# A change to a kernel

A Trainium2 kernel in raw Bass. Each change is traced through the code before it is run; then its result is given, and at the end why.

## The inputs

The reference program's inputs, by name, type and shape:

~~~text
x: float32 [4, 256, 256]
fside_BxSxS_0: float32 [4, 256, 256]
cond_512: float32 [4, 64]
L0_cond_w: float32 [256]
L0_cond_u: float32 [256]
L0_ffn_w_router: float32 [256]
L0_ffn_wq: float32 [256, 2048]
L0_ffn_bq: float32 [2048]
L0_ffn_wk: float32 [256, 1024]
L0_ffn_bk: float32 [1024]
L0_ffn_wv: float32 [256, 1024]
L0_ffn_bv: float32 [1024]
L0_ffn_wo: float32 [2048, 256]
L0_ffn_w_gate: float32 [256, 1024]
L0_ffn_w_up: float32 [256, 1024]
L0_ffn_w_down: float32 [1024, 256]
L0_ffn_ln1_w: float32 [256]
L0_ffn_ln2_w: float32 [256]
L1_cond_w: float32 [256]
L1_cond_u: float32 [256]
L1_ffn_gate_w: float32 [256, 64]
L1_ffn_bias: float32 [64]
L1_ffn_w_gate: float32 [64, 256, 96]
L1_ffn_w_up: float32 [64, 256, 96]
L1_ffn_w_down: float32 [64, 96, 256]
L1_ffn_ws_gate: float32 [256, 96]
L1_ffn_ws_up: float32 [256, 96]
L1_ffn_ws_down: float32 [96, 256]
L2_cond_w: float32 [256]
L2_cond_u: float32 [256]
L2_ffn_gate_w: float32 [8, 256]
L2_ffn_w_up: float32 [704, 256]
L2_ffn_w_gate: float32 [704, 256]
L2_ffn_w_down: float32 [256, 704]
L2_ffn_up_A: float32 [8, 16, 256]
L2_ffn_up_B: float32 [8, 704, 16]
L2_ffn_gate_A: float32 [8, 16, 256]
L2_ffn_gate_B: float32 [8, 704, 16]
L2_ffn_down_A: float32 [8, 16, 704]
L2_ffn_down_B: float32 [8, 256, 16]
L3_cond_w: float32 [256]
L3_cond_u: float32 [256]
L3_ffn_w_gating: float32 [2, 256, 1024]
L3_ffn_w_linear: float32 [1024, 256]
~~~

## The kernel

This version passes the check below. Parts that the changes do not touch are left out, as marked.

~~~python
from contextlib import ExitStack
import numpy as np
import concourse.bass as bass
import concourse.mybir as mybir
F32, BF16, U32, I32, I16 = (mybir.dt.float32, mybir.dt.bfloat16, mybir.dt.uint32, mybir.dt.int32, mybir.dt.int16)
ALU = mybir.AluOpType
ACT = mybir.ActivationFunctionType
AX = mybir.AxisListType
P = 128
B, T, C = 4, 256, 256
N = B * T
CT = C // P
NT = N // P
TD = 64
LAYERS = 4
CHUNK = 512
NCH = N // CHUNK
TOP = T // 8
HD, NH, NKV = 128, 16, 8
QK = NH + NKV
F0 = 1024
F0T = F0 // P
PICKED = -3e38
NOWHERE = 3e38
E1, K1, F1, G1, KG1 = 64, 6, 96, 8, 4
CAP = 2 * (2 * 128 * K1 // E1)
SLOTS = E1 * CAP
ST = SLOTS // P
GE = 8
NG = E1 // GE
GS = GE * CAP
GT = GS // P
ROW = C + E1
XRING = 12
LOW = -1e30
E2, R2, H2 = 8, 16, 704
# ... lines 37 to 39 left out
F3T = F3 // P
E4_MIN = 2.0 ** -6
E4_NAN = 2.0 ** 119.15
K_ID, K_IOTA, K_DESC = 0, P, P + N
K_CAUS = K_DESC + N
K_TAB = K_CAUS + P
TABW = 192
K_JM = K_TAB + 2 * TABW
K_BB = K_JM + TOP
K_EM = K_BB + 1
K_W = K_EM + ST * E1
V_W, V_U, V_WR, V_LN1, V_LN2 = 0, 8, 16, 18, 20
V_N = 22
def build(nc, I, out):
    ctx = ExitStack()
    with ctx:
        def sb(name, shape, dt=F32):
            return ctx.enter_context(nc.sbuf_tensor(name, shape, dt))
        sems = {}
        def S(name):
            if name not in sems:
                sems[name] = ctx.enter_context(nc.semaphore(name))
            return sems[name]
        xT, kT, ekT, ekvT, cT = (sb(n, [P, CT, N]) for n in ("xT", "kT", "ekT", "ekvT", "cT"))
        ratio = [sb(f"ratio{i}", [P, CT, N]) for i in range(2)]
        wA, wB, wC, wD = (sb(n, [P, CT, N]) for n in ("wkv_a", "wkv_b", "wkv_c", "wkv_d"))
# ... lines 66 to 72 left out
        AC = 25780
        arena = sb("arena", [P, AC])
        bank = [ctx.enter_context(nc.psum_tensor(f"bank{i}", [P, CHUNK], F32)) for i in range(8)]
        scratch = nc.dram_tensor("token_rows", [N + 1, ROW], F32, kind="Internal").ap()
        slotd = nc.dram_tensor("slot_tokens", [E1, CAP], F32, kind="Internal").ap()
        ident = const[:, K_ID:K_ID + P]
# ... lines 79 to 85 left out
        def at(off, *dims, rows=P):
            n = int(np.prod(dims))
            assert off + n <= AC, (off, dims)
            v = arena[0:rows, off:off + n]
            if len(dims) == 2:
                v = v.rearrange("p (a b) -> p a b", b=dims[1])
            if len(dims) == 3:
                v = v.rearrange("p (a b c) -> p a b c", b=dims[1], c=dims[2])
            return v
# ... lines 95 to 117 left out
        GW = GE * (2 * CT * F1 + C)
# ... lines 119 to 129 left out
        PW = 3 * GT * C // 2
# ... lines 131 to 149 left out
        aup, aga = at(2816, CT, P), at(3072, CT, P)
# ... lines 151 to 153 left out
        o = 10240
        zu, zg = at(o, N), at(o + N, N); lbuf = [at(o + 512 * i, 512) for i in range(8)]; o += 4096
        mt2, cw2 = at(o - 2048, N, rows=2 + 2 * E2), at(o - 1024, N, rows=2)
        m1b, m2b, c1b, c2b = (at(o + N * i, N) for i in range(4)); o += 4 * N
        zu1, zud, zg1, zgd = (at(o + N * i, N) for i in range(4)); o += 4 * N
        lg2, v82, i82, i82f = (at(o + 64 * i, NT, E2) for i in range(4)); o += 256
        oh2 = at(o, NT, 2 + 2 * E2); o += NT * (2 + 2 * E2)
        spread2 = at(2 * GW, 2, P, rows=2 + 2 * E2)
        s2 = at(o, 16, rows=2); gw2 = at(o + 16, CT, E2); o += 32
        wl3 = at(o, F3T * C // 2).bitcast(BF16).rearrange("p (a b) -> p a b", b=C); o += F3T * C // 2
        assert o <= AC, o
        c8 = at(0, N).bitcast(BF16).rearrange("p (a b) -> p a b", a=CT)
        mg3 = at(1024, CT, N)
        tmp3 = at(3072, CT, N)
        o = 10240
        g3 = [at(o + 256 * i, 256).bitcast(BF16) for i in range(2)]; o += 512
        gg3 = [at(o + 256 * i, 256).bitcast(BF16) for i in range(2)]; o += 512
        u3 = [at(o + 256 * i, 256).bitcast(BF16) for i in range(2)]; o += 512
        a3 = at(o, 256).bitcast(BF16); e3 = at(o + 256, 256).bitcast(BF16); b3 = at(o + 512, 256).bitcast(BF16)
        n3 = at(o + 768, 256).bitcast(BF16); o += 1024
        q3 = [at(o + 256 * i, 256).bitcast(BF16) for i in range(3)]; o += 768
        y3 = [at(o + 256 * i, 256).bitcast(BF16) for i in range(2)]; o += 512
        r3 = [at(o + 512 * i, 512) for i in range(2)]; o += 1024
        block = ctx.enter_context(nc.Block())
        def l2bufs(it):
            return lbuf[0], lbuf[1], lbuf[3 + (it % 2)], lbuf[2], lbuf[5 + (it % 2)], lbuf[7]
# ... lines 180 to 201 left out
            def experts(g):
                if g >= 2:
                    sp.wait_ge(S("ffn1_done"), g - 1)
                r = ring[g % 2]
                e = slice(g * GE, (g + 1) * GE)
                sp.dma_start(r["g"], I["w_gate1"][:, e, :]).then_inc(S(f"ring{g % 2}_in"), 16)
                sp.dma_start(r["u"], I["w_up1"][:, e, :]).then_inc(S(f"ring{g % 2}_in"), 16)
                sp.dma_start(r["d"], I["w_down1"][:, e, :]).then_inc(S(f"ring{g % 2}_in"), 16)
# ... lines 210 to 245 left out
        def _(pool):
            steps = [0]
            def step(ins):
                steps[0] += 1
                ins.then_inc(S("pool_step"), 1)
                pool.wait_ge(S("pool_step"), steps[0])
            g = nc.gpsimd
            def wkv_num(l):
                pool.wait_ge(S("num_scans"), l + 1)
                step(g.tensor_tensor(wA[:], wA[:], wB[:], ALU.add))
                step(g.tensor_tensor(wA[:], wA[:], ekvT[:], ALU.subtract))
                pool.wait_ge(S("euk_ready"), l + 1)
                step(g.tensor_tensor(wB[:], wD[:], kT[:], ALU.mult))
                g.tensor_tensor(wA[:], wA[:], wB[:], ALU.add).then_inc(S("num_ready"), 1)
            wkv_num(0)
            wkv_num(1)
            pool.wait_ge(S("scatter0_done"), 4)
            pool.wait_ge(S("x1_ready"), 4)
            g.memset(zrow, 0.0).then_inc(S("zrow_ready"), 1)
            for j in range(2):
                pool.wait_ge(S("shg_ready"), j + 1)
                pool.wait_ge(S("shu_read"), j + 1)
                cc = slice(j * CHUNK, (j + 1) * CHUNK)
                g.tensor_tensor(shh[:, cc], shh[:, cc], shg[:, cc], ALU.mult).then_inc(S("shh_ready"), 1)
            pool.wait_ge(S("toki_ready"), 1)
            pool.wait_ge(S("rows_out"), 48)
            for t in range(ST):
                if t >= XRING:
                    pool.wait_ge(S("xgT_done"), (t - XRING) // GT + 1)
                    pool.wait_ge(S("wslot_ready"), 1)
                g.indirect_dma_start(xg[:, t % XRING, :], None, scratch[:, :],
                                     bass.IndirectOffsetOnAxis(ap=toki[:, t:t + 1].bitcast(U32), axis=0)
                                     ).then_inc(S(f"gather{t // GT % 4}"), 16)
            wkv_num(2)
            wkv_num(3)
            for it in range(NCH * H2T):
                ch, f = divmod(it, H2T)
                fw = H2W[f]
                su, t1, c1, t2, c2, mix = l2bufs(it)
                cc = slice(ch * CHUNK, (ch + 1) * CHUNK)
                pool.wait_ge(S("h2_ready"), 2 * it + 1)
                g.tensor_tensor(c1[0:fw], t1[0:fw], c1b[0:fw, cc], ALU.mult).then_inc(S("ch_ready"), 1)
                pool.wait_ge(S("h2_ready"), 2 * it + 2)
                g.tensor_tensor(c2[0:fw], t2[0:fw], c2b[0:fw, cc], ALU.mult).then_inc(S("ch_ready"), 1)
                pool.wait_ge(S("ch_ready"), 3 * it + 2)
                if it >= 1:
                    pool.wait_ge(S("down2_done"), it)
                g.tensor_tensor(mix[0:fw], c1[0:fw], c2[0:fw], ALU.add).then_inc(S("ch_ready"), 1)
        @block.scalar
        def _(act):
            steps = [0]
            def step(ins):
                steps[0] += 1
                ins.then_inc(S("act_step"), 1)
                act.wait_ge(S("act_step"), steps[0])
            s = nc.scalar
            def euk(l):
                act.wait_ge(S("euk_arg"), l + 1)
                s.activation(wD[:], wD[:], ACT.Exp).then_inc(S("euk_ready"), 1)
            def den_guess(l):
                act.wait_ge(S("den_ready"), l + 1)
                step(s.activation(ratio[l % 2][:], wC[:], ACT.Ln))
                s.activation(ratio[l % 2][:], ratio[l % 2][:], ACT.Exp, scale=-1.0).then_inc(S("guess_ready"), 1)
            def gate(l):
                for ct in range(CT):
                    if l == 0:
                        act.wait_ge(S("x_in"), 16)
                    else:
                        act.wait_ge(S(f"x{l}_ready"), 2 * ct + 2 if l < 3 else 4)
                    s.activation(cT[:, ct, :], xT[:, ct, :], ACT.Sigmoid).then_inc(S("sig_ready"), 1)
            act.wait_ge(S("vecs_in"), 16)
            step(s.activation(dw[:], vecs[:, V_W:V_W + 8], ACT.Exp))
            s.activation(dw[:], dw[:], ACT.Exp, scale=-1.0).then_inc(S("dw_ready"), 1)
            act.wait_ge(S("tsum_ready"), 1)
            s.activation(tf[:], tsum[:], ACT.Exp, scale=-1.0).then_inc(S("tfe_ready"), 1)
            act.wait_ge(S("kc_ready"), 1)
            s.activation(ekT[:], wA[:], ACT.Exp).then_inc(S("ek_ready"), 1)
            euk(0)
            gate(0)
# ... lines 325 to 369 left out
            for g in range(NG):
                for ct in range(CT):
                    act.wait_ge(S("xgT_done"), g + 1)
                    if g >= 2:
                        act.wait_ge(S("gu1_done"), g - 1)
                    s.copy(xgT[g % 2][:, ct, :], bank[6 + ct][:, 0:GS]).then_inc(S("xgT_ready"), 1)
                act.wait_ge(S("gu1_done"), g + 1)
                if g >= 1:
                    act.wait_ge(S("h1_ready"), g)
                s.activation(sg1, bank[4][0:F1, 0:GS], ACT.Silu).then_inc(S("sg1_ready"), 1)
                if g in (2, 5):
                    euk(2 if g == 2 else 3)
                if g in (4, 7):
                    den_guess(2 if g == 4 else 3)
                for ct in range(CT):
                    act.wait_ge(S("ffn1_done"), g + 1)
                    if g >= 1:
                        act.wait_ge(S("outtr_done"), g)
                    s.copy(outT1[:, ct, :], bank[6 + ct][:, 0:GS]).then_inc(S("outT_ready"), 1)
            gate(2)
            act.wait_ge(S("shift2"), 1)
            s.activation(cw2, cw2, ACT.Exp).then_inc(S("exp2"), 1)
            for it in range(NCH * H2T):
                fw = H2W[it % H2T]
                su, t1, c1, t2, c2, mix = l2bufs(it)
                bu = bank[2 * (it % 2)]
                for k in range(2):
                    act.wait_ge(S(("first2_done", "second2_done")[k]), it + 1)
                    if 2 * it + k >= 1:
                        act.wait_ge(S("h2_ready"), 2 * it + k)
                    s.activation(su[0:fw], bu[0:fw, :], ACT.Silu).then_inc(S("silu2"), 1)
            gate(3)
            for it in range(NCH * F3T):
                act.wait_ge(S("gu3_done"), it + 1)
                if it >= 2:
                    act.wait_ge(S("prod3"), it - 1)
                step(s.copy(g3[it % 2], bank[2 * (it % 2)][:]))
                s.copy(u3[it % 2], bank[2 * (it % 2) + 1][:]).then_inc(S("u3_ready"), 1)
                s.activation(gg3[it % 2], g3[it % 2], ACT.Gelu_apprx_tanh).then_inc(S("gelu3"), 1)
                if it % F3T == F3T - 1:
                    for ct in range(CT):
# ... lines 411 to 415 left out
        def _(dve):
            steps = [0]
            def step(ins):
                steps[0] += 1
                ins.then_inc(S("dve_step"), 1)
                dve.wait_ge(S("dve_step"), steps[0])
            v = nc.vector
            def den_scans(l):
                for ct in range(CT):
                    for b in range(B):
                        d = dec[:, 2 * l + ct, b:b + 1].to_broadcast([P, T])
                        x = ekT[:, ct, b * T:(b + 1) * T]
                        v.tensor_tensor_scan(wC[:, ct, b * T:(b + 1) * T], d, x, 0.0, ALU.mult, ALU.add)
                        last = v.tensor_tensor_scan(back(wD, ct, b), d, back(ekT, ct, b), 0.0, ALU.mult, ALU.add)
                step(last)
                step(v.tensor_tensor(wC[:], wC[:], wD[:], ALU.add))
                for ct in range(CT):
                    last = v.tensor_scalar(wD[:, ct, :], kT[:, ct, :], vecs[:, V_U + 2 * l + ct:V_U + 2 * l + ct + 1], 30.0,
                                           ALU.add, ALU.min)
                last.then_inc(S("euk_arg"), 1)
            def back(buf, ct, b):
                return buf[:, ct, b * T:(b + 1) * T][:, ::-1]
            def num_scans(l):
                for ct in range(CT):
                    for b in range(B):
                        d = dec[:, 2 * l + ct, b:b + 1].to_broadcast([P, T])
                        v.tensor_tensor_scan(wA[:, ct, b * T:(b + 1) * T], d, ekvT[:, ct, b * T:(b + 1) * T], 0.0, ALU.mult, ALU.add)
                        last = v.tensor_tensor_scan(back(wB, ct, b), d, back(ekvT, ct, b), 0.0, ALU.mult, ALU.add)
                last.then_inc(S("num_scans"), 1)
            def den(l):
                step(v.tensor_tensor(wC[:], wC[:], ekT[:], ALU.subtract))
                dve.wait_ge(S("euk_ready"), l + 1)
                step(v.tensor_tensor(wC[:], wC[:], wD[:], ALU.add))
                v.tensor_scalar(wC[:], wC[:], 1e-8, None, ALU.max).then_inc(S("den_ready"), 1)
            def newton(l):
                y = ratio[l % 2][:]
                dve.wait_ge(S("guess_ready"), l + 1)
                step(v.tensor_tensor(wC[:], wC[:], y, ALU.mult))
                step(v.scalar_tensor_tensor(wC[:], wC[:], -2.0, y, ALU.add, ALU.mult))
            def quotient(l):
                dve.wait_ge(S("num_ready"), l + 1)
                for b in range(B):
                    last = v.scalar_tensor_tensor(ratio[l % 2][:, :, b * T:(b + 1) * T], wA[:, :, b * T:(b + 1) * T],
                                                  nosc[:, b:b + 1], wC[:, :, b * T:(b + 1) * T], ALU.mult, ALU.mult)
                last.then_inc(S("ratio_ready"), 1)
                dve.wait_ge(S("ratio_ready"), l + 1)
            def cond(l):
                for ct in range(CT):
                    dve.wait_ge(S("sig_ready"), 2 * l + ct + 1)
                    v.tensor_tensor(cT[:, ct, :], cT[:, ct, :], ratio[l % 2][:, ct, :], ALU.mult).then_inc(S("c_ready"), 1)
# ... lines 466 to 511 left out
            def sumsq(x, c):
                step(v.tensor_tensor(sq, x, x, ALU.mult))
                step(v.reduce_sum(col0[:, c:c + 1], sq, AX.X))
                v.tensor_scalar(col0[:, c:c + 1], col0[:, c:c + 1], 1.0 / C, 1e-6, ALU.mult, ALU.add).then_inc(S("ssq0"), 1)
# ... lines 516 to 644 left out
            def slot_weights(h):
                for t in range(4):
                    dve.wait_ge(S(f"gather{t}"), 16 * GT * (h + 1))
                if h == 0:
                    dve.wait_ge(S("shdown_done"), 1)
                step(v.tensor_tensor(wsel, xg[:, :, C:ROW], emask[:, h * XRING:(h + 1) * XRING, :], ALU.mult))
                v.reduce_sum(wslot[:, h * XRING:(h + 1) * XRING], wsel, AX.X).then_inc(S("wslot_ready"), 1)
                dve.wait_ge(S("wslot_ready"), h + 1)
            slot_weights(0)
            for g in range(NG):
# ... lines 655 to 660 left out
                if g >= 2:
                    dve.wait_ge(S("scat1_done"), (g - 1) * GT)
                for t in range(GT):
                    i = g * GT + t
                    v.tensor_scalar(st1[g % 2][:, t, :], iota, tokf[:, i:i + 1], None, ALU.is_equal).then_inc(S("st1_ready"), 1)
                dve.wait_ge(S("outtr_done"), g + 1)
                for t0, t1_, bk in ((0, 2, 4), (2, 3, 5)):
                    n = t1_ - t0
                    i = g * GT + t0
                    v.tensor_tensor(outw[:, t0:t1_, :], bank[bk][:, 0:n * C].rearrange("p (a c) -> p a c", a=n),
                                    wslot[:, i:i + n].unsqueeze(2).to_broadcast([P, n, C]), ALU.mult).then_inc(S("out1_ready"), 1)
                dve.wait_ge(S("out1_ready"), 2 * g + 2)
                for s_ in range(2):
                    step(v.tensor_copy(part1[g % 2][:, s_, :, :], outw))
                    step(v.tensor_tensor(outw, outw, part1[g % 2][:, s_, :, :], ALU.subtract))
                v.tensor_copy(part1[g % 2][:, 2, :, :], outw).then_inc(S("part1_ready"), 1)
                dve.wait_ge(S("part1_ready"), g + 1)
                if g == 1:
                    den_scans(2)
                if g == 2:
                    num_scans(2)
                if g == 3:
                    den(2)
                if g == 4:
                    newton(2)
                    quotient(2)
                    den_scans(3)
                if g == 5:
                    num_scans(3)
                if g == 6:
                    den(3)
            for i in range(4):
                ct, ch = divmod(i, 2)
                if i == 0:
                    dve.wait_ge(S("scat1_done"), ST)
                xx = xT[:, ct, ch * CHUNK:(ch + 1) * CHUNK]
                v.tensor_tensor(xx, xx, bank[i][:], ALU.add).then_inc(S("x2_ready"), 1)
            cond(2)
            dve.wait_ge(S("logit2_done"), 1)
# ... lines 700 to 717 left out
                                     ident[0:2 + 2 * E2, 2 + k * E2:2 + (k + 1) * E2].unsqueeze(2).to_broadcast([2 + 2 * E2, E2, R2]))
            last.then_inc(S("mt2_ready"), 1)
            dve.wait_ge(S("mt2_ready"), 1)
            vt = mt2[0:2, :].rearrange("p (b t) -> p b t", b=B)
            ct2 = cw2.rearrange("p (b t) -> p b t", b=B)
            step(v.reduce_max(s2[:, 0:B], vt, AX.X))
            v.tensor_tensor(ct2, vt, s2[:, 0:B].unsqueeze(2).to_broadcast([2, B, T]), ALU.subtract).then_inc(S("shift2"), 1)
            for i in range(4):
                k, j = divmod(i, 2)
                dve.wait_ge(S("mb2_done"), i + 1)
                last = v.tensor_scalar((m1b, m2b)[k][:, j * CHUNK:(j + 1) * CHUNK], bank[i][:], 2.0, None, ALU.mult)
                last.then_inc(S("mb2_ready"), 1)
            dve.wait_ge(S("exp2"), 1)
            step(v.reduce_sum(s2[:, B:2 * B], ct2, AX.X))
            step(v.reciprocal(s2[:, B:2 * B], s2[:, B:2 * B]))
            v.tensor_tensor(ct2, ct2, s2[:, B:2 * B].unsqueeze(2).to_broadcast([2, B, T]), ALU.mult).then_inc(S("cw2_ready"), 1)
            for i in range(4):
                z, j = divmod(i, 2)
                dve.wait_ge(S("z2_done"), i + 1)
                last = v.tensor_copy((zu, zg)[z][:, j * CHUNK:(j + 1) * CHUNK], bank[4 + i][:])
                last.then_inc(S("z2_read"), 1)
            dve.wait_ge(S("z2_read"), 4)
            v.tensor_tensor(zu1, zu, m1b, ALU.mult)
            v.tensor_tensor(zg1, zg, m1b, ALU.mult)
            v.tensor_tensor(zud, zu, m2b, ALU.mult)
            step(v.tensor_tensor(zgd, zg, m2b, ALU.mult))
            v.tensor_tensor(zud, zud, zu1, ALU.subtract)
            v.tensor_tensor(zgd, zgd, zg1, ALU.subtract).then_inc(S("zm_ready"), 1)
            for i in range(4):
                k, j = divmod(i, 2)
                dve.wait_ge(S("cb2_done"), i + 1)
                last = v.tensor_copy((c1b, c2b)[k][:, j * CHUNK:(j + 1) * CHUNK], bank[i][:])
                last.then_inc(S("cb2_ready"), 1)
            newton(3)
            quotient(3)
            def round_weights(i, part):
                raw, dst = ((wA, wg3[:, 0, :]), (wB, wg3[:, 1, :]), (wC, wl3))[i]
                raw, grid = raw[:].rearrange("p a b -> p (a b)"), wD[:].rearrange("p a b -> p (a b)")
                if part == 0:
                    dve.wait_ge(S("w3_in"), 48)
                    step(v.tensor_scalar(grid.bitcast(I32), raw.bitcast(I32), 0x7F800000, None, ALU.bitwise_and))
                    step(v.tensor_scalar(grid, grid, E4_MIN, 1.5 * 2.0 ** 20, ALU.max, ALU.mult))
                if part == 1:
                    step(v.tensor_tensor(raw, raw, grid, ALU.add))
                    step(v.tensor_tensor(raw, raw, grid, ALU.subtract))
                if part == 2:
                    step(v.tensor_scalar(grid, raw, E4_NAN, 0.0, ALU.mult, ALU.mult))
                    if len(dst.shape) == 3:
                        dst = dst.rearrange("p a b -> p (a b)")
                    step(v.tensor_tensor(dst, raw, grid, ALU.add))
            for it in range(NCH * H2T):
# ... lines 769 to 779 left out
                    round_weights(*divmod(it, 3))
                if it == 9:
                    v.engine_nop().then_inc(S("w3_ready"), 1)
                if f == H2T - 1:
                    dve.wait_ge(S("down2_done"), it + 1)
                    d1, d2 = zu1[:, cc], zud[:, cc]
                    v.tensor_tensor(d1, bank[6][:], m1b[:, cc], ALU.mult)
                    step(v.tensor_tensor(d2, bank[7][:], m2b[:, cc], ALU.mult))
                    v.tensor_tensor(d1, d1, d2, ALU.add).then_inc(S("dm2_ready"), 1)
                    for ct in range(CT):
                        dve.wait_ge(S("y2_done"), ch + 1)
                        xx = xT[:, ct, cc]
                        v.tensor_tensor(xx, xx, bank[4 + ct][:], ALU.add).then_inc(S("x3_ready"), 1)
            cond(3)
            dve.wait_ge(S("c_ready"), 8)
            step(v.tensor_scalar(mg3.bitcast(I32), cT[:].bitcast(I32), 0x7F800000, None, ALU.bitwise_and))
            step(v.tensor_scalar(mg3, mg3, E4_MIN, 1.5 * 2.0 ** 20, ALU.max, ALU.mult))
            step(v.tensor_tensor(tmp3, cT[:], mg3, ALU.add))
            step(v.tensor_tensor(tmp3, tmp3, mg3, ALU.subtract))
            step(v.tensor_scalar(mg3, tmp3, E4_NAN, 0.0, ALU.mult, ALU.mult))
            v.tensor_tensor(c8, tmp3, mg3, ALU.add).then_inc(S("c8_ready"), 1)
            for it in range(NCH * F3T):
                dve.wait_ge(S("u3_ready"), it + 1)
                dve.wait_ge(S("gelu3"), it + 1)
                v.tensor_tensor(a3, gg3[it % 2], u3[it % 2], ALU.mult).then_inc(S("prod3"), 1)
                dve.wait_ge(S("prod3"), it + 1)
                step(v.tensor_scalar(e3.bitcast(I16), a3.bitcast(I16), 0x7F80, None, ALU.bitwise_and))
                step(v.tensor_scalar(e3, e3, E4_MIN, 24.0, ALU.max, ALU.mult))
                step(v.tensor_tensor(b3, a3, e3, ALU.add))
                step(v.tensor_tensor(b3, b3, e3, ALU.subtract))
                step(v.tensor_scalar(n3, b3, E4_NAN, 0.0, ALU.mult, ALU.mult))
                if it >= 3:
                    dve.wait_ge(S("down3_done"), it - 2)
                v.tensor_tensor(q3[it % 3], b3, n3, ALU.add).then_inc(S("q3_ready"), 1)
                if it % F3T == F3T - 1:
                    ch = it // F3T
# ... lines 816 to 821 left out
        def _(pe):
            mm, tr = nc.tensor.matmul, nc.tensor.transpose
            def tokens_to_rows(banks, layer):
                for i in range(NT):
                    bk = bank[banks[i // 2]]
                    for ct in range(CT):
                        o_ = (i % 2) * C + ct * P
                        last = tr(bk[:, o_:o_ + P], cT[:, ct, i * P:(i + 1) * P], ident)
                    if i % 2:
                        last.then_inc(S(f"ctr{layer}_done"), 1)
# ... lines 832 to 854 left out
            def rows_to_channels(n):
                pe.wait_ge(S("xn_ready"), n + 1)
                for ct in range(CT):
                    last = tr(bank[6][:, ct * P:(ct + 1) * P], xn[:, ct * P:(ct + 1) * P], ident)
                last.then_inc(S("xnT_done"), 1)
# ... lines 860 to 953 left out
            def rows_in(g):
                pe.wait_ge(S(f"gather{g % 4}"), 16 * GT * (g // 4 + 1))
                if g == 0:
                    pe.wait_ge(S("v48_ready"), 1)
                else:
                    pe.wait_ge(S("outT_ready"), 2 * g)
                for t in range(GT):
                    i = g * GT + t
                    for ct in range(CT):
                        last = tr(bank[6 + ct][:, t * P:(t + 1) * P], xg[:, i % XRING, ct * P:(ct + 1) * P], ident)
                last.then_inc(S("xgT_done"), 1)
# ... lines 965 to 979 left out
            def down(g):
                r = ring[g % 2]
                pe.wait_ge(S("h1_ready"), g + 1)
                for e in range(GE):
                    for ct in range(CT):
                        last = mm(bank[6 + ct][:, e * CAP:(e + 1) * CAP], r["d"][:, e, ct * P:(ct + 1) * P],
                                  h1[:, e * CAP:(e + 1) * CAP], start=True, stop=True)
                last.then_inc(S("ffn1_done"), 1)
            def rows_out(g):
                pe.wait_ge(S("outT_ready"), 2 * g + 2)
                for t in range(GT):
                    for ct in range(CT):
                        last = tr(bank[4 + t // 2][:, (t % 2) * C + ct * P:(t % 2) * C + (ct + 1) * P],
                                  outT1[:, ct, t * P:(t + 1) * P], ident)
                last.then_inc(S("outtr_done"), 1)
            def scatter(g, t):
                i = g * GT + t
                pe.wait_ge(S("st1_ready"), i + 1)
                pe.wait_ge(S("part1_ready"), g + 1)
                for ct in range(CT):
                    for s_ in range(3):
                        for ch in range(NCH):
                            last = mm(bank[2 * ct + ch][:], part1[g % 2][:, s_, t, ct * P:(ct + 1) * P],
                                      st1[g % 2][:, t, ch * CHUNK:(ch + 1) * CHUNK], start=False, stop=(i == ST - 1 and s_ == 2))
                last.then_inc(S("scat1_done"), 1)
# ... lines 1005 to 1016 left out
            for t in range(GT):
                scatter(NG - 1, t)
            pe.wait_ge(S("c_ready"), 6)
            pe.wait_ge(S("gw2_in"), 16)
            for i in range(NT):
                for ct in range(CT):
                    last = mm(bank[4][:, i * E2:(i + 1) * E2], cT[:, ct, i * P:(i + 1) * P], gw2[:, ct, :],
                              start=(ct == 0), stop=(ct == CT - 1))
            last.then_inc(S("logit2_done"), 1)
            pe.wait_ge(S("oh2_ready"), 1)
            W2 = 2 + 2 * E2
            for i in range(NT):
                last = tr(bank[5 + i // 4][0:W2, (i % 4) * P:(i % 4 + 1) * P], oh2[:, i, :], ident)
                if i % 4 == 3:
                    last.then_inc(S("ohT2_done"), 1)
            pe.wait_ge(S("mt2_ready"), 1)
            pe.wait_ge(S("x2_ready"), 4)
            for i in range(4):
                k, j = divmod(i, 2)
                mm(bank[i][:], spread2[:, k, :],
                   mt2[:, j * CHUNK:(j + 1) * CHUNK], start=True, stop=True).then_inc(S("mb2_done"), 1)
            pe.wait_ge(S("w2a_in"), 96)
            for i in range(4):
                z, j = divmod(i, 2)
                for ct in range(CT):
                    last = mm(bank[4 + i][:], (aup, aga)[z][:, ct, :], cT[:, ct, j * CHUNK:(j + 1) * CHUNK],
                              start=(ct == 0), stop=(ct == CT - 1))
                last.then_inc(S("z2_done"), 1)
            pe.wait_ge(S("cw2_ready"), 1)
            for i in range(4):
                k, j = divmod(i, 2)
                pe.wait_ge(S("mb2_ready"), i + 1)
                mm(bank[i][:], ident[0:2, k:k + 1].to_broadcast([2, P]), cw2[:, j * CHUNK:(j + 1) * CHUNK],
                   start=True, stop=True).then_inc(S("cb2_done"), 1)
            pe.wait_ge(S("zm_ready"), 1)
            pe.wait_ge(S("w2b_in"), 80)
            pe.wait_ge(S("cb2_ready"), 4)
            def gu2(it, k):
                ch, f = divmod(it, H2T)
                fw = H2W[f]
                cc = slice(ch * CHUNK, (ch + 1) * CHUNK)
                fs = slice(f * P, f * P + fw)
                bu, bg = bank[2 * (it % 2)], bank[2 * (it % 2) + 1]
                if k:
                    pe.wait_ge(S("h2_ready"), 2 * it + 1)
                elif it >= 2:
                    pe.wait_ge(S("h2_ready"), 2 * (it - 1))
                for bk, w, lb, z in ((bu, wup2, bup, (zu1, zud)[k]), (bg, wga2, bga, (zg1, zgd)[k])):
                    if k == 0:
                        for ct in range(CT):
                            mm(bk[0:fw, :], w[:, ct, fs], cT[:, ct, cc], start=(ct == 0), stop=False, skip_group_check=True)
                    last = mm(bk[0:fw, :], lb[:, fs], z[:, cc], start=False, stop=True, skip_group_check=True)
                last.then_inc(S(("first2_done", "second2_done")[k]), 1)
            def down2(it):
                ch, f = divmod(it, H2T)
                fw = H2W[f]
                su, t1, c1, t2, c2, mix = l2bufs(it)
                if f == 0 and ch:
                    pe.wait_ge(S("dm2_ready"), ch)
                    pe.wait_ge(S("x3_ready"), 2 * ch)
                pe.wait_ge(S("ch_ready"), 3 * it + 2)
                for k, cc_ in ((0, c1), (1, c2)):
                    mm(bank[6 + k][:], adn[0:fw, f, :], cc_[0:fw], start=(f == 0), stop=(f == H2T - 1))
                pe.wait_ge(S("ch_ready"), 3 * it + 3)
                for ct in range(CT):
                    last = mm(bank[4 + ct][:], wdn2[0:fw, f, ct * P:(ct + 1) * P], mix[0:fw], start=(f == 0), stop=False)
                last.then_inc(S("down2_done"), 1)
            NI = NCH * H2T
            gu2(0, 0)
            for it in range(NI):
                if it + 1 < NI:
                    gu2(it + 1, 0)
                gu2(it, 1)
# ... lines 1090 to 1096 left out
                        last = mm(bank[4 + ct][:], bdn[:, ct * P:(ct + 1) * P], zu1[:, ch * CHUNK:(ch + 1) * CHUNK],
                                  start=False, stop=True)
                    last.then_inc(S("y2_done"), 1)
            pe.wait_ge(S("c8_ready"), 1)
            pe.wait_ge(S("w3_ready"), 1)
            def gu3(it):
                ch, f = divmod(it, F3T)
                cc = slice(ch * CHUNK, (ch + 1) * CHUNK)
                if it >= 2:
                    pe.wait_ge(S("u3_ready"), it - 1)
                    pe.wait_ge(S("gelu3"), it - 1)
                for bk, o_ in ((bank[2 * (it % 2)], 0), (bank[2 * (it % 2) + 1], F3)):
                    for ct in range(CT):
                        last = mm(bk[:], wg3[:, ct, o_ + f * P:o_ + (f + 1) * P], c8[:, ct, cc], start=(ct == 0), stop=(ct == CT - 1))
                last.then_inc(S("gu3_done"), 1)
# ... lines 1112 to 1136 left out
def kernel(**inp):
# ... lines 1138 to 1140 left out
    def halves(w):
        return np.ascontiguousarray(w.reshape(-1, P, w.shape[1]).transpose(1, 0, 2))
    def cols(v):
        return v.reshape(CT, P).T
# ... lines 1145 to 1175 left out
    for name, x in arr.items():
        maps["in_" + name] = np.ascontiguousarray(x)
        aps[name] = nc.dram_tensor("in_" + name, list(x.shape), mybir.dt.from_np(x.dtype), kind="ExternalInput").ap()
    out = nc.dram_tensor("out_x", [P, CT, N], F32, kind="ExternalOutput").ap()
# ... lines 1180 to 1184 left out
~~~

## The check

Each version is built for the chip and then run in the instruction-level simulator with its race detector on. The run must end, and the outputs must be finite and agree with the reference within bounds. A version can fail by a data race, a semaphore race, a deadlock, NaN or inf, wrong values, a read of memory that it has not written, or a refusal by the build. The simulator fills memory that was never written with NaN and refuses most reads of bytes that still belong to an earlier tile. The race detector takes semaphore waits and drains, with what follows from them, as order. Queue order serves between TensorE's matmuls and transposes, except in the row-tile case below; on another engine it does not order a compute instruction's write after an earlier compute instruction's read, whatever the distance. It also counts as data races, when nothing orders them, two engines on one PSUM bank and 32-partition quadrant, reads included; two matmuls from different row tiles of one tiling mode into one bank and quadrant; and two Pool instructions in which different Q7 cores both read or both write the same 16 partitions, the cores being counted from each operand's start partition. A wait on an engine's compute instruction covers its earlier compute instructions. Most reads of SBUF or PSUM bytes last written under another tensor's name are refused, padding included.

## Change 1, to the kernel above

~~~diff
--- before.py
+++ after.py
@@ -162,14 +162,13 @@
         s2 = at(o, 16, rows=2); gw2 = at(o + 16, CT, E2); o += 32
         wl3 = at(o, F3T * C // 2).bitcast(BF16).rearrange("p (a b) -> p a b", b=C); o += F3T * C // 2
         assert o <= AC, o
-        c8 = at(0, N).bitcast(BF16).rearrange("p (a b) -> p a b", a=CT)
-        mg3 = at(1024, CT, N)
-        tmp3 = at(3072, CT, N)
+        c8 = wA[:, 0, :].bitcast(BF16).rearrange("p (a b) -> p a b", a=CT)
+        mg3, tmp3 = wB, wD
         o = 10240
         g3 = [at(o + 256 * i, 256).bitcast(BF16) for i in range(2)]; o += 512
         gg3 = [at(o + 256 * i, 256).bitcast(BF16) for i in range(2)]; o += 512
         u3 = [at(o + 256 * i, 256).bitcast(BF16) for i in range(2)]; o += 512
-        a3 = at(o, 256).bitcast(BF16); e3 = at(o + 256, 256).bitcast(BF16); b3 = at(o + 512, 256).bitcast(BF16)
+        a3 = [at(o + 4096 + 256 * i, 256).bitcast(BF16) for i in range(2)]; e3 = at(o + 256, 256).bitcast(BF16); b3 = at(o + 512, 256).bitcast(BF16)
         n3 = at(o + 768, 256).bitcast(BF16); o += 1024
         q3 = [at(o + 256 * i, 256).bitcast(BF16) for i in range(3)]; o += 768
         y3 = [at(o + 256 * i, 256).bitcast(BF16) for i in range(2)]; o += 512
@@ -276,8 +275,12 @@
                 g.indirect_dma_start(xg[:, t % XRING, :], None, scratch[:, :],
                                      bass.IndirectOffsetOnAxis(ap=toki[:, t:t + 1].bitcast(U32), axis=0)
                                      ).then_inc(S(f"gather{t // GT % 4}"), 16)
-            wkv_num(2)
+                if t == XRING + GT - 1:
+                    wkv_num(2)
             wkv_num(3)
+            pool.wait_ge(S("mb2_ready"), 4)
+            g.tensor_tensor(zud, m2b, m1b, ALU.subtract).then_inc(S("mdiff_ready"), 1)
+            pool.wait_ge(S("cb2_read"), 4)
             for it in range(NCH * H2T):
                 ch, f = divmod(it, H2T)
                 fw = H2W[f]
@@ -291,6 +294,23 @@
                 if it >= 1:
                     pool.wait_ge(S("down2_done"), it)
                 g.tensor_tensor(mix[0:fw], c1[0:fw], c2[0:fw], ALU.add).then_inc(S("ch_ready"), 1)
+            def round_input(ch):
+                cc = slice(ch * CHUNK, (ch + 1) * CHUNK)
+                m, t = mg3[:, :, cc], tmp3[:, :, cc]
+                pool.wait_ge(S("mg3_ready"), ch + 1)
+                step(g.tensor_tensor(t, cT[:, :, cc], m, ALU.add))
+                step(g.tensor_tensor(t, t, m, ALU.subtract))
+                step(g.tensor_scalar(m, t, E4_NAN, 0.0, ALU.mult, ALU.mult))
+                g.tensor_tensor(c8[:, :, cc], t, m, ALU.add).then_inc(S("c8_ready"), 1)
+            round_input(0)
+            for it in range(NCH * F3T):
+                pool.wait_ge(S("u3_ready"), it + 1)
+                pool.wait_ge(S("gelu3"), it + 1)
+                if it >= 2:
+                    pool.wait_ge(S("a3_read"), it - 1)
+                g.tensor_tensor(a3[it % 2], gg3[it % 2], u3[it % 2], ALU.mult).then_inc(S("prod3"), 1)
+                if it == 1:
+                    round_input(1)
         @block.scalar
         def _(act):
             steps = [0]
@@ -311,8 +331,12 @@
                     if l == 0:
                         act.wait_ge(S("x_in"), 16)
                     else:
-                        act.wait_ge(S(f"x{l}_ready"), 2 * ct + 2 if l < 3 else 4)
+                        act.wait_ge(S(f"x{l}_ready"), 2 * ct + 2)
                     s.activation(cT[:, ct, :], xT[:, ct, :], ACT.Sigmoid).then_inc(S("sig_ready"), 1)
+            def gate3(ch):
+                cc = slice(ch * CHUNK, (ch + 1) * CHUNK)
+                act.wait_ge(S("x3_ready"), 2 * ch + 2)
+                s.activation(cT[:, :, cc], xT[:, :, cc], ACT.Sigmoid).then_inc(S("sig3_ready"), 1)
             act.wait_ge(S("vecs_in"), 16)
             step(s.activation(dw[:], vecs[:, V_W:V_W + 8], ACT.Exp))
             s.activation(dw[:], dw[:], ACT.Exp, scale=-1.0).then_inc(S("dw_ready"), 1)
@@ -377,18 +401,26 @@
                 if g >= 1:
                     act.wait_ge(S("h1_ready"), g)
                 s.activation(sg1, bank[4][0:F1, 0:GS], ACT.Silu).then_inc(S("sg1_ready"), 1)
-                if g in (2, 5):
-                    euk(2 if g == 2 else 3)
-                if g in (4, 7):
-                    den_guess(2 if g == 4 else 3)
+                if g in (1, 6):
+                    euk(2 if g == 1 else 3)
+                if g in (3, 7):
+                    den_guess(2 if g == 3 else 3)
                 for ct in range(CT):
                     act.wait_ge(S("ffn1_done"), g + 1)
                     if g >= 1:
                         act.wait_ge(S("outtr_done"), g)
                     s.copy(outT1[:, ct, :], bank[6 + ct][:, 0:GS]).then_inc(S("outT_ready"), 1)
             gate(2)
+            for i in range(4):
+                z, j = divmod(i, 2)
+                act.wait_ge(S("z2_done"), i + 1)
+                s.copy((zu, zg)[z][:, j * CHUNK:(j + 1) * CHUNK], bank[i][:]).then_inc(S("z2_read"), 1)
             act.wait_ge(S("shift2"), 1)
             s.activation(cw2, cw2, ACT.Exp).then_inc(S("exp2"), 1)
+            for i in range(4):
+                k, j = divmod(i, 2)
+                act.wait_ge(S("cb2_done"), i + 1)
+                s.copy((c1b, c2b)[k][:, j * CHUNK:(j + 1) * CHUNK], bank[4 + i][:]).then_inc(S("cb2_read"), 1)
             for it in range(NCH * H2T):
                 fw = H2W[it % H2T]
                 su, t1, c1, t2, c2, mix = l2bufs(it)
@@ -398,7 +430,9 @@
                     if 2 * it + k >= 1:
                         act.wait_ge(S("h2_ready"), 2 * it + k)
                     s.activation(su[0:fw], bu[0:fw, :], ACT.Silu).then_inc(S("silu2"), 1)
-            gate(3)
+                if it == 9:
+                    gate3(0)
+            gate3(1)
             for it in range(NCH * F3T):
                 act.wait_ge(S("gu3_done"), it + 1)
                 if it >= 2:
@@ -663,6 +697,20 @@
                 for t in range(GT):
                     i = g * GT + t
                     v.tensor_scalar(st1[g % 2][:, t, :], iota, tokf[:, i:i + 1], None, ALU.is_equal).then_inc(S("st1_ready"), 1)
+                if g == 0:
+                    den_scans(2)
+                if g == 1:
+                    num_scans(2)
+                if g == 2:
+                    den(2)
+                if g == 4:
+                    newton(2)
+                    quotient(2)
+                if g == 5:
+                    den_scans(3)
+                if g == 6:
+                    num_scans(3)
+                    den(3)
                 dve.wait_ge(S("outtr_done"), g + 1)
                 for t0, t1_, bk in ((0, 2, 4), (2, 3, 5)):
                     n = t1_ - t0
@@ -675,20 +723,8 @@
                     step(v.tensor_tensor(outw, outw, part1[g % 2][:, s_, :, :], ALU.subtract))
                 v.tensor_copy(part1[g % 2][:, 2, :, :], outw).then_inc(S("part1_ready"), 1)
                 dve.wait_ge(S("part1_ready"), g + 1)
-                if g == 1:
-                    den_scans(2)
-                if g == 2:
-                    num_scans(2)
-                if g == 3:
-                    den(2)
-                if g == 4:
-                    newton(2)
-                    quotient(2)
-                    den_scans(3)
-                if g == 5:
-                    num_scans(3)
-                if g == 6:
-                    den(3)
+            newton(3)
+            quotient(3)
             for i in range(4):
                 ct, ch = divmod(i, 2)
                 if i == 0:
@@ -718,38 +754,34 @@
                                      ident[0:2 + 2 * E2, 2 + k * E2:2 + (k + 1) * E2].unsqueeze(2).to_broadcast([2 + 2 * E2, E2, R2]))
             last.then_inc(S("mt2_ready"), 1)
             dve.wait_ge(S("mt2_ready"), 1)
+            def masks(k):
+                for j in range(2):
+                    dve.wait_ge(S("mb2_done"), 2 * k + j + 1)
+                    v.tensor_scalar((m1b, m2b)[k][:, j * CHUNK:(j + 1) * CHUNK], bank[4 + 2 * k + j][:], 2.0, None,
+                                    ALU.mult).then_inc(S("mb2_ready"), 1)
+                dve.wait_ge(S("mb2_ready"), 2 * k + 2)
             vt = mt2[0:2, :].rearrange("p (b t) -> p b t", b=B)
             ct2 = cw2.rearrange("p (b t) -> p b t", b=B)
+            masks(0)
+            dve.wait_ge(S("z2_read"), 4)
+            v.tensor_tensor(zu1, zu, m1b, ALU.mult).then_inc(S("zm_ready"), 1)
+            v.tensor_tensor(zg1, zg, m1b, ALU.mult).then_inc(S("zm_ready"), 1)
+            masks(1)
             step(v.reduce_max(s2[:, 0:B], vt, AX.X))
             v.tensor_tensor(ct2, vt, s2[:, 0:B].unsqueeze(2).to_broadcast([2, B, T]), ALU.subtract).then_inc(S("shift2"), 1)
-            for i in range(4):
-                k, j = divmod(i, 2)
-                dve.wait_ge(S("mb2_done"), i + 1)
-                last = v.tensor_scalar((m1b, m2b)[k][:, j * CHUNK:(j + 1) * CHUNK], bank[i][:], 2.0, None, ALU.mult)
-                last.then_inc(S("mb2_ready"), 1)
+            dve.wait_ge(S("mdiff_ready"), 1)
+            v.tensor_tensor(zgd, zg, zud, ALU.mult).then_inc(S("zm_ready"), 1)
+            v.tensor_tensor(zud, zu, zud, ALU.mult).then_inc(S("zm_ready"), 1)
             dve.wait_ge(S("exp2"), 1)
             step(v.reduce_sum(s2[:, B:2 * B], ct2, AX.X))
             step(v.reciprocal(s2[:, B:2 * B], s2[:, B:2 * B]))
             v.tensor_tensor(ct2, ct2, s2[:, B:2 * B].unsqueeze(2).to_broadcast([2, B, T]), ALU.mult).then_inc(S("cw2_ready"), 1)
-            for i in range(4):
-                z, j = divmod(i, 2)
-                dve.wait_ge(S("z2_done"), i + 1)
-                last = v.tensor_copy((zu, zg)[z][:, j * CHUNK:(j + 1) * CHUNK], bank[4 + i][:])
-                last.then_inc(S("z2_read"), 1)
-            dve.wait_ge(S("z2_read"), 4)
-            v.tensor_tensor(zu1, zu, m1b, ALU.mult)
-            v.tensor_tensor(zg1, zg, m1b, ALU.mult)
-            v.tensor_tensor(zud, zu, m2b, ALU.mult)
-            step(v.tensor_tensor(zgd, zg, m2b, ALU.mult))
-            v.tensor_tensor(zud, zud, zu1, ALU.subtract)
-            v.tensor_tensor(zgd, zgd, zg1, ALU.subtract).then_inc(S("zm_ready"), 1)
-            for i in range(4):
-                k, j = divmod(i, 2)
-                dve.wait_ge(S("cb2_done"), i + 1)
-                last = v.tensor_copy((c1b, c2b)[k][:, j * CHUNK:(j + 1) * CHUNK], bank[i][:])
-                last.then_inc(S("cb2_ready"), 1)
-            newton(3)
-            quotient(3)
+            def cond3(ch):
+                cc = slice(ch * CHUNK, (ch + 1) * CHUNK)
+                dve.wait_ge(S("sig3_ready"), ch + 1)
+                step(v.tensor_tensor(cT[:, :, cc], cT[:, :, cc], ratio[3 % 2][:, :, cc], ALU.mult))
+                step(v.tensor_scalar(mg3[:, :, cc].bitcast(I32), cT[:, :, cc].bitcast(I32), 0x7F800000, None, ALU.bitwise_and))
+                v.tensor_scalar(mg3[:, :, cc], mg3[:, :, cc], E4_MIN, 1.5 * 2.0 ** 20, ALU.max, ALU.mult).then_inc(S("mg3_ready"), 1)
             def round_weights(i, part):
                 raw, dst = ((wA, wg3[:, 0, :]), (wB, wg3[:, 1, :]), (wC, wl3))[i]
                 raw, grid = raw[:].rearrange("p a b -> p (a b)"), wD[:].rearrange("p a b -> p (a b)")
@@ -780,6 +812,8 @@
                     round_weights(*divmod(it, 3))
                 if it == 9:
                     v.engine_nop().then_inc(S("w3_ready"), 1)
+                if it == 10:
+                    cond3(0)
                 if f == H2T - 1:
                     dve.wait_ge(S("down2_done"), it + 1)
                     d1, d2 = zu1[:, cc], zud[:, cc]
@@ -790,22 +824,14 @@
                         dve.wait_ge(S("y2_done"), ch + 1)
                         xx = xT[:, ct, cc]
                         v.tensor_tensor(xx, xx, bank[4 + ct][:], ALU.add).then_inc(S("x3_ready"), 1)
-            cond(3)
-            dve.wait_ge(S("c_ready"), 8)
-            step(v.tensor_scalar(mg3.bitcast(I32), cT[:].bitcast(I32), 0x7F800000, None, ALU.bitwise_and))
-            step(v.tensor_scalar(mg3, mg3, E4_MIN, 1.5 * 2.0 ** 20, ALU.max, ALU.mult))
-            step(v.tensor_tensor(tmp3, cT[:], mg3, ALU.add))
-            step(v.tensor_tensor(tmp3, tmp3, mg3, ALU.subtract))
-            step(v.tensor_scalar(mg3, tmp3, E4_NAN, 0.0, ALU.mult, ALU.mult))
-            v.tensor_tensor(c8, tmp3, mg3, ALU.add).then_inc(S("c8_ready"), 1)
+            cond3(1)
             for it in range(NCH * F3T):
-                dve.wait_ge(S("u3_ready"), it + 1)
-                dve.wait_ge(S("gelu3"), it + 1)
-                v.tensor_tensor(a3, gg3[it % 2], u3[it % 2], ALU.mult).then_inc(S("prod3"), 1)
                 dve.wait_ge(S("prod3"), it + 1)
-                step(v.tensor_scalar(e3.bitcast(I16), a3.bitcast(I16), 0x7F80, None, ALU.bitwise_and))
+                a = a3[it % 2]
+                step(v.tensor_scalar(e3.bitcast(I16), a.bitcast(I16), 0x7F80, None, ALU.bitwise_and))
                 step(v.tensor_scalar(e3, e3, E4_MIN, 24.0, ALU.max, ALU.mult))
-                step(v.tensor_tensor(b3, a3, e3, ALU.add))
+                v.tensor_tensor(b3, a, e3, ALU.add).then_inc(S("a3_read"), 1)
+                dve.wait_ge(S("a3_read"), it + 1)
                 step(v.tensor_tensor(b3, b3, e3, ALU.subtract))
                 step(v.tensor_scalar(n3, b3, E4_NAN, 0.0, ALU.mult, ALU.mult))
                 if it >= 3:
@@ -1023,6 +1049,14 @@
                     last = mm(bank[4][:, i * E2:(i + 1) * E2], cT[:, ct, i * P:(i + 1) * P], gw2[:, ct, :],
                               start=(ct == 0), stop=(ct == CT - 1))
             last.then_inc(S("logit2_done"), 1)
+            pe.wait_ge(S("x2_ready"), 4)
+            pe.wait_ge(S("w2a_in"), 96)
+            for i in range(4):
+                z, j = divmod(i, 2)
+                for ct in range(CT):
+                    last = mm(bank[i][:], (aup, aga)[z][:, ct, :], cT[:, ct, j * CHUNK:(j + 1) * CHUNK],
+                              start=(ct == 0), stop=(ct == CT - 1))
+                last.then_inc(S("z2_done"), 1)
             pe.wait_ge(S("oh2_ready"), 1)
             W2 = 2 + 2 * E2
             for i in range(NT):
@@ -1030,27 +1064,17 @@
                 if i % 4 == 3:
                     last.then_inc(S("ohT2_done"), 1)
             pe.wait_ge(S("mt2_ready"), 1)
-            pe.wait_ge(S("x2_ready"), 4)
             for i in range(4):
                 k, j = divmod(i, 2)
-                mm(bank[i][:], spread2[:, k, :],
+                mm(bank[4 + i][:], spread2[:, k, :],
                    mt2[:, j * CHUNK:(j + 1) * CHUNK], start=True, stop=True).then_inc(S("mb2_done"), 1)
-            pe.wait_ge(S("w2a_in"), 96)
-            for i in range(4):
-                z, j = divmod(i, 2)
-                for ct in range(CT):
-                    last = mm(bank[4 + i][:], (aup, aga)[z][:, ct, :], cT[:, ct, j * CHUNK:(j + 1) * CHUNK],
-                              start=(ct == 0), stop=(ct == CT - 1))
-                last.then_inc(S("z2_done"), 1)
-            pe.wait_ge(S("cw2_ready"), 1)
-            for i in range(4):
-                k, j = divmod(i, 2)
-                pe.wait_ge(S("mb2_ready"), i + 1)
-                mm(bank[i][:], ident[0:2, k:k + 1].to_broadcast([2, P]), cw2[:, j * CHUNK:(j + 1) * CHUNK],
-                   start=True, stop=True).then_inc(S("cb2_done"), 1)
-            pe.wait_ge(S("zm_ready"), 1)
-            pe.wait_ge(S("w2b_in"), 80)
-            pe.wait_ge(S("cb2_ready"), 4)
+            def weights_to_rows():
+                pe.wait_ge(S("cw2_ready"), 1)
+                for i in range(4):
+                    k, j = divmod(i, 2)
+                    pe.wait_ge(S("mb2_ready"), i + 1)
+                    mm(bank[4 + i][:], ident[0:2, k:k + 1].to_broadcast([2, P]), cw2[:, j * CHUNK:(j + 1) * CHUNK],
+                       start=True, stop=True).then_inc(S("cb2_done"), 1)
             def gu2(it, k):
                 ch, f = divmod(it, H2T)
                 fw = H2W[f]
@@ -1061,16 +1085,23 @@
                     pe.wait_ge(S("h2_ready"), 2 * it + 1)
                 elif it >= 2:
                     pe.wait_ge(S("h2_ready"), 2 * (it - 1))
+                else:
+                    pe.wait_ge(S("z2_read"), 4)
                 for bk, w, lb, z in ((bu, wup2, bup, (zu1, zud)[k]), (bg, wga2, bga, (zg1, zgd)[k])):
                     if k == 0:
                         for ct in range(CT):
                             mm(bk[0:fw, :], w[:, ct, fs], cT[:, ct, cc], start=(ct == 0), stop=False, skip_group_check=True)
+                    if it == 0:
+                        pe.wait_ge(S("zm_ready"), 2 * k + 2)
                     last = mm(bk[0:fw, :], lb[:, fs], z[:, cc], start=False, stop=True, skip_group_check=True)
                 last.then_inc(S(("first2_done", "second2_done")[k]), 1)
             def down2(it):
                 ch, f = divmod(it, H2T)
                 fw = H2W[f]
                 su, t1, c1, t2, c2, mix = l2bufs(it)
+                if it == 0:
+                    pe.wait_ge(S("w2b_in"), 80)
+                    pe.wait_ge(S("cb2_read"), 4)
                 if f == 0 and ch:
                     pe.wait_ge(S("dm2_ready"), ch)
                     pe.wait_ge(S("x3_ready"), 2 * ch)
@@ -1083,6 +1114,7 @@
                 last.then_inc(S("down2_done"), 1)
             NI = NCH * H2T
             gu2(0, 0)
+            weights_to_rows()
             for it in range(NI):
                 if it + 1 < NI:
                     gu2(it + 1, 0)
@@ -1097,11 +1129,11 @@
                         last = mm(bank[4 + ct][:], bdn[:, ct * P:(ct + 1) * P], zu1[:, ch * CHUNK:(ch + 1) * CHUNK],
                                   start=False, stop=True)
                     last.then_inc(S("y2_done"), 1)
-            pe.wait_ge(S("c8_ready"), 1)
             pe.wait_ge(S("w3_ready"), 1)
             def gu3(it):
                 ch, f = divmod(it, F3T)
                 cc = slice(ch * CHUNK, (ch + 1) * CHUNK)
+                pe.wait_ge(S("c8_ready"), ch + 1)
                 if it >= 2:
                     pe.wait_ge(S("u3_ready"), it - 1)
                     pe.wait_ge(S("gelu3"), it - 1)
~~~

### Trace

1. The hunks in order.
 - Layout: `c8` moves to `wA`, `mg3`/`tmp3` to `wB`/`wD`, and `a3` becomes two 256-word buffers at `o + 4096`.
 - Pool gathers: `wkv_num(2)` moves inside the loop at t = 14. `zud = m2b - m1b` is added with `mdiff_ready`, then a wait on `cb2_read`.
 - Pool tail: `round_input`, and the `a3` product, incrementing `prod3`.
 - Scalar: `gate3` by chunk with `sig3_ready`. `euk`/`den_guess` trips shift to g = 1, 6 and 3, 7. Copies fill `zu`/`zg` from banks 0-3 and `c1b`/`c2b` from banks 4-7.
 - Vector, wkv: the calls move ahead of the `outtr_done` wait, and `newton(3)`/`quotient(3)` follow the g loop.
 - Vector, layer 2: `masks`, then the `zu1`, `zg1`, `zgd`, `zud` products each incrementing `zm_ready`. `cond3` is by chunk and `a3_read` is added.
 - TensorE: z2 goes to banks 0-3, mb2 and cb2 to banks 4-7. `weights_to_rows` follows `gu2(0, 0)`, and waits are spread over `gu2`, `down2` and `gu3`.

2. Layout. `wA[:, 0, :]` holds 1024 fp32 words, which is 2048 bf16, equal to CT·N = 2·1024. At `a3`, o = 10240 + 3·512 = 11776, so the pair occupies 15872 to 16384. With `m1b` at 14336 and `m2b` at 15360, this is the second half of `m2b`. Could Pool overwrite it while it is still needed? The last printed reader is `step(v.tensor_tensor(d2, bank[7][:], m2b[:, cc], ALU.mult))`, followed by `x3_ready`. Scalar's `gate3(1)` waits for `x3_ready` 4 before it produces any `gelu3`, and Pool waits on `gelu3`. That orders the reuse. `wg3`'s place is left out.

3. Pool gathers. CAP = 48, ST = 24, GT = 3, NG = 8. t = 12 to 14 need `xgT_done` 1 and `wslot_ready` 1. Then `wkv_num(2)` needs `num_scans` 3 and `euk_ready` 3. Does either depend on gather 15? `den_scans(2)` runs on Vector at g = 0 before `outtr_done` 1, Scalar's `euk(2)` at g = 1 takes `euk_arg` 3, and `num_scans(2)` comes at g = 1. Those trips use gathers of t below 12, so gather 15 (group 5) follows without a cycle on the printed lines.

4. The other wkv trips. `den(2)` at g = 2 takes `euk_ready` 3 from Scalar's g = 1. `den_guess(2)` at Scalar's g = 3 takes `den_ready` 3, and `newton(2)` at g = 4 takes `guess_ready` 3. `den_scans(3)` at g = 5 overwrites `wC`/`wD`. Pool's `wD` read ended under `num_ready` 3, which `quotient(2)` waited for, and that function's own reads end under its `ratio_ready` wait. At g = 6, `den(3)` needs `euk(3)`, which stands before Scalar's outT copies of g = 6 and depends on `euk_arg` 4 from g = 5. `den_guess(3)` at g = 7 feeds `newton(3)` after the loop. The h1 lines are left out; nothing printed closes a cycle.

5. TensorE's z2 in banks 0-3: the earlier Vector reads of those banks end at `x2_ready` 4, which is now waited before z2. Scalar's copies then raise `z2_read` to 4, and `gu2(0, 0)` and `gu2(1, 0)` wait on that through the `else` branch. mb2 into banks 4-7 follows `mt2_ready`, after the one-hot transposes are consumed. cb2 waits `mb2_ready` i + 1 before refilling bank 4 + i, and `down2(0)` waits `cb2_read` 4. Banks are handed over in order.

6. `mdiff_ready`: Pool waits `mb2_ready` 4, so both masks are complete, then writes `zud` from SBUF operands, which is legal for GpSimd. Vector waits `mdiff_ready` 1 before reading `zud`. The Pool-to-Vector crossing is ordered.

7. The next two Vector instructions are

 `v.tensor_tensor(zgd, zg, zud, ALU.mult).then_inc(S("zm_ready"), 1)`
 `v.tensor_tensor(zud, zu, zud, ALU.mult).then_inc(S("zm_ready"), 1)`

 The first reads all 1024 columns of `zud`; the second writes the same 1024 columns. Is there a wait between them? `zm_ready` goes to 3 and then 4, but Vector never waits on it; only TensorE does, with `pe.wait_ge(S("zm_ready"), 2 * k + 2)`. Neither instruction is wrapped in `step`, and no drain stands between. The check says queue order on an engine other than TensorE does not order a write after an earlier read, whatever the distance. The Trainium skill's Vector page says the per-op DRAIN is a start-to-start gap and not a data-visibility fence, so it supplies no semaphore order either. The pair is an unordered read and write of `zud`, met once on every run.

8. Could an earlier wait cover it? `mdiff_ready` precedes the reader, and `exp2` follows the writer. The removed block had `step(v.tensor_tensor(zgd, zg, m2b, ALU.mult))` before `zud` was rewritten, and that wait went with it. Nothing orders the new pair.

9. `su` is `lbuf[0]`, the first half of `zu`. Could Scalar's first Silu overwrite `zu` while Vector still reads it for `zud`? `first2_done` 1 needs only `zm_ready` 2. However, Scalar first waits `cb2_done` 4, which comes from TensorE's `cw2_ready` wait, and that increment is later on Vector than the `zud` product. A wait on it covers the earlier ones, so this overlap is ordered.

10. Layer 3. H2T = 6, so `x3_ready` 2 comes at it = 5 and Scalar's `gate3(0)` at it = 9 can pass. `cond3(0)` on Vector at it = 10 follows `round_weights`, whose last trip is it = 8 and which ends each part in `step`; hence `wB`, `wD` and `wA` are free. Pool's `round_input` waits `mg3_ready` and steps its own chain. TensorE waits `c8_ready` ch + 1.

11. The `a3` loop: at it = 0 and 1 Pool writes both buffers, and at it = 2 it needs `a3_read` 1, raised by Vector's last reader of buffer 0. Vector's `b3` rewrite in the next trip follows two `step` waits, which cover the earlier `q3` read. `e3` is last read by the subtract, whose own `step` wait covers it. This loop has the waits that the `zud` pair lacks.

12. Weighing: no deadlock, semaphore ambiguity or illegal operand emerged from the printed lines. Step 7 is certain on every schedule, since both instructions always run back to back without a wait. Values might well come out right, but the race detector should report Vector's write of `zud` against the preceding read. The forecast is a data race.

Verdict before the run: it fails with a data race (chance of passing: 4 in 100).

### Result

The version failed with a data race.

~~~text
RaceCondition: Single-core race (core 0)
WRITE(arena) without proper synchronization with prior op WRITE(arena) which is Activation instruction #103, but this WRITE is only synchronized with Activation instructions through #102.
Prior Instruction I-692 : ACT TensorCopy wait:S[z2_done]>=1 out=[dt.float32@arena_set+10240:[[25780, 128], [1, 512]]] in=[dt.float32@bank0_set:[[512, 128], [1, 512]]]  update:S[z2_read]++1
Current Instruction I-1665 : DVE TensorCopy out=[dt.float32@arena_set+10240:[[25780, 18], [1, 128]]] in=[dt.float32@const_set+2:[[4257, 18], [1, 8], [0, 16]]] 
~~~

## Trying a fix

The message names Scalar's z2 copy I-692, writing 512 columns at arena+10240 (`zu`), and Vector's copy I-1665, writing 18 rows and 128 columns at the same offset from `const`. GW is 8·(2·2·96 + 256) = 5120, so `spread2` at `2 * GW` is 10240: the first 256 words of `zu`. Formerly `zu` was filled after the `spread2` matmuls. The z2 matmuls moved earlier, and Scalar's `s.copy((zu, zg)...` now runs beside its construction. A repair that moves `spread2` must give it words unused until `mb2_done` 4. `zgd` qualifies: its product follows `masks(1)`, whereas `zu1` and `zg1` are written earlier. Separately, `zm_ready` 3 supplies a wait between step 7's `zud` read and overwrite.

~~~diff
--- before.py
+++ after.py
@@ -159,5 +159,5 @@
         lg2, v82, i82, i82f = (at(o + 64 * i, NT, E2) for i in range(4)); o += 256
         oh2 = at(o, NT, 2 + 2 * E2); o += NT * (2 + 2 * E2)
-        spread2 = at(2 * GW, 2, P, rows=2 + 2 * E2)
+        spread2 = zgd[0:2 + 2 * E2, 0:2 * P].rearrange("p (a b) -> p a b", b=P)
         s2 = at(o, 16, rows=2); gw2 = at(o + 16, CT, E2); o += 32
         wl3 = at(o, F3T * C // 2).bitcast(BF16).rearrange("p (a b) -> p a b", b=C); o += F3T * C // 2
@@ -772,4 +772,5 @@
             dve.wait_ge(S("mdiff_ready"), 1)
             v.tensor_tensor(zgd, zg, zud, ALU.mult).then_inc(S("zm_ready"), 1)
+            dve.wait_ge(S("zm_ready"), 3)
             v.tensor_tensor(zud, zu, zud, ALU.mult).then_inc(S("zm_ready"), 1)
             dve.wait_ge(S("exp2"), 1)
~~~

`spread2` then lies at 21504 to 21760, clear of `zu`, `zg`, `mt2`, both masks and Pool's `zud`. TensorE finishes reading it before `mb2_done` 4, which Vector awaits before writing `zgd`. The `zm_ready` 3 wait is met by Vector's own three products, so it adds no cycle. The remaining risk is an earlier owner of those words, or an ordering in left-out DMA lines that the first message hid; passing is more likely than not. Chance of passing: 77 in 100.

The patched version passed the check.

The pass confirms, in the simulator and not on a chip, that `spread2` is safe inside `zgd`. Moving it cures the fault and gives up nothing of the change. The `zm_ready` 3 wait was not tested alone, and no run reported the `zud` pair. By the rule of the check that queue order on Vector does not order a write after an earlier read, nothing else printed orders that pair.

## Why change 1 failed

The deciding rule comes from the stated check: writes by two engines to the same bytes need a semaphore order. Before the change Vector did both writes, with its `mb2_done` waits between them.

A chip could be harmed: a mask-spreading matrix can overwrite part of z2, or the copy can destroy the matrix before it is read. The Trainium skill's overview calls such unsynchronised access a real hazard.

The trace in hindsight. The forecast of a data race was right, but for another pair than the one reported. Step 7 decided it, on the two `zud` products, while no step computed `2 * GW`.

Step 7 follows from the stated rule. The prediction in step 12 is not borne out: "the race detector should report Vector's write of `zud`". The message names another pair, and the patched version adds a wait at the `zud` pair, so its pass does not show whether the detector would have refused it.

Step 5 followed the banks of the z2 copies but left their arena destination untested. The numbers in step 2 (11776, 15872, 16384) recount correctly. Step 10 rested on the left-out condition before `round_weights`. The pass settles, in the simulator only, what steps 2, 3 and 4 left to lines that are not printed.

To carry over. When a write into a hand-placed arena moves earlier or to another engine, compute the word range of its destination and of every alias still live there, including those placed by another constant such as `2 * GW`, and find the semaphore that orders them.
